# A change to a kernel

A Trainium2 kernel in Tile for eight cores. Each change is traced through the code before it is run; then its result is given, and at the end why.

## The inputs

From the reference program:

~~~python
kernel_name = 'mk_flamingo_gated_d1_seqx_r4_59e8da'
~~~

The reference program's inputs, by name, type and shape, before any split over the cores:

~~~text
x: bfloat16 [4, 512, 512]
fside_BxS2xS2_0: bfloat16 [4, 512, 512]
ctx_1024: bfloat16 [4, 512, 256]
g_xattn: bfloat16 [1]
g_ffn: bfloat16 [1]
L0_ffn_gate_w: bfloat16 [16, 512]
L0_ffn_w_gate: bfloat16 [16, 512, 352]
L0_ffn_w_up: bfloat16 [16, 512, 352]
L0_ffn_w_down: bfloat16 [16, 352, 512]
L0_ffn_ws_gate: bfloat16 [512, 704]
L0_ffn_ws_up: bfloat16 [512, 704]
L0_ffn_ws_down: bfloat16 [704, 512]
~~~

## The kernel

This version passes the check below. Parts that the changes do not touch are left out, as marked.

~~~python
import concourse.bass as bass
from concourse import mybir
from concourse.libnrt import ArmIdentity, get_dma_mask_from_physical
F32 = mybir.dt.float32
BF = mybir.dt.bfloat16
F16 = mybir.dt.float16
I32 = mybir.dt.int32
U32 = mybir.dt.uint32
U16 = mybir.dt.uint16
ALU = mybir.AluOpType
AF = mybir.ActivationFunctionType
AX = mybir.AxisListType
E = mybir.EngineType
GROUPS = [list(range(8))]
CORES = ("core_a", "core_b", "hbm")
PAIRS = ("core_a", "core_b")
EPS = 1e-6
LN_EPS = 1e-5
MAGIC = 1536.0
BIG = 2048.0
ROWS = 2304
MCH = [(0, 128), (128, 128), (256, 96)]
SCH = [(0, 128), (128, 128), (256, 128), (384, 128), (512, 128), (640, 64)]
def input_shard_spec():
    return {
        "x": (PAIRS, "hbm", None),
        "fside_BxS2xS2_0": (PAIRS, None, None),
        "ctx_1024": (PAIRS, None, None),
        "L0_ffn_w_gate": (CORES, None, None),
        "L0_ffn_w_up": (CORES, None, None),
        "L0_ffn_w_down": (CORES, None, None),
    }
def kernel(tc, ins, outs):
    nc = tc.nc
    V, S, G, T = nc.vector, nc.scalar, nc.gpsimd, nc.tensor
# ... lines 36 to 38 left out
    def after(ins_, *events):
        for e in events:
            tc.add_manual_dep(
                ins_.ins, e.ins.name,
                mybir.DependencyInfo(mybir.DependencyClass.Sync, mybir.DependencyReason.DATA),
                reason="load order",
            )
        return ins_
    with (
# ... lines 48 to 51 left out
        tc.psum_pool(name="ps", bufs=7) as pp,
        tc.psum_pool(name="fin", bufs=1) as fp,
        tc.manual_schedule(engines={E.PE, E.Activation, E.DVE, E.Pool, E.SP}),
    ):
        def st(shape, dt=F32, name=None, pool=None, **k):
            return (pool or sp).tile(shape, dt, name=name, **k)
        def ps(shape, dt=F32):
            return pp.tile(shape, dt, name="ps", tag="ps")
        def fl(t):
            return t[:].rearrange("p a b -> p (a b)")
# ... lines 62 to 79 left out
        xg = nc.dram_tensor("xg", [2560, 514], U16)
        wt = nc.dram_tensor("wt", [2560, 16], F16)
        yp = nc.dram_tensor("yp", [ROWS, 512], BF)
        e255d = nc.dram_tensor("e255d", [16, 512], BF)
# ... lines 84 to 86 left out
        m_all = st([128, 8, 32], F16, "m_all")
        parts = [st([128, 8, 256], BF, f"parts{q}") for q in range(4)]
        fin_all = [st([128, 8, 256], BF, f"fin_all{q}") for q in range(4)]
        zero = st([128, 1056], BF, "zero", cp)
        V.memset(zero[:, 0:512], 0.0)
# ... lines 92 to 94 left out
        def table(f):
            S.activation(warm[:], lneps[:], f)
# ... lines 97 to 106 left out
        V.tensor_scalar(out=id32[:], in0=iota_f[:], scalar1=col[:], scalar2=None, op0=ALU.is_equal)
        idb = st([128, 128], BF, "idb", cp)
        V.tensor_copy(idb[:], id32[:])
        id16 = st([128, 128], F16, "id16", cp)
        S.copy(id16[:], id32[:])
        hot = fp.tile([128, 512], F32, name="hot")
        def heat(n, cols=512):
            for _ in range(n):
                T.matmul(hot[:, 0:cols], zero[:, 0:128], zero[:, 0:cols], start=True, stop=True)
        heat(6)
        cc_ctx = tc.collective(
            replica_groups=GROUPS, sems=22,
            shared_outs=[amx_all[:], ama_all[:], wq[:], xg[:, :], wt[:, :], m_all[:], e255d[:, :]]
            + [t[:] for t in parts] + [t[:] for t in fin_all],
        )
        with cc_ctx as cc:
            sems = cc.sems
            def send(i, dst, src, **kind):
                return cc.remote_dma_broadcast_einops(dst, src, remote_sem=sems[i], **kind)
            def bcast(i, dst, src, **kind):
                inc = send(i, dst, src, **kind)
                return cc.wait_inc(sems[i], inc, acquire=[dst])
            def stats(src, j, mv):
                b6 = rp.tile([128, 6], F32, name="b6")
                V.bn_stats(out=b6[:], in_=src)
                V.bn_aggr(out=mv[:, j], in_=b6[:])
            def rowbc(colt, n, b=None, lo=0):
                b = b or ps([128, n, 128])
                for c in range(n):
                    T.transpose(b[:, lo + c], colt[:, lo + c:lo + c + 1].broadcast_to([128, 128]), id32[:])
                return b
# ... lines 138 to 159 left out
            def iota_part(i):
                G.tensor_scalar(out=iotaL[:, 32 * i:32 * i + 32], in0=iota_i[:, 32 * i:32 * i + 32].unsqueeze(2).broadcast_to([128, 32, 16]), scalar1=-BIG, scalar2=None, op0=ALU.add)
            iota_part(0)
            mv = st([128, 2, 2], F32, "mv")
# ... lines 164 to 184 left out
            V.tensor_tensor(out=ta[:, 0], in0=aw[:, 0], in1=aw[:, 1], op=ALU.max)
            V.tensor_reduce(out=amx[:, 0], in_=pT[0][:], axis=AX.X, op=ALU.max, apply_absolute_value=True)
            V.tensor_reduce(out=amx[:, 1], in_=pT[1][:], axis=AX.X, op=ALU.max, apply_absolute_value=True)
            got1 = bcast(0, amx_all[:], fl(amx), repeat="R p f -> S p R f")
            G.memset(zero[:, 512:1056], 0.0)
# ... lines 190 to 196 left out
            def colmax_t(t, n):
                p = ps([128, n, 128], BF)
                for c in range(n):
                    T.transpose(p[:, c], t[:, c * 128:(c + 1) * 128], idb[:])
                return p
            def colmax(p, n, name):
                m = st([128, n], F32, name + "m")
                V.tensor_reduce(out=m[:], in_=p[:], axis=AX.X, op=ALU.max, apply_absolute_value=True)
                m1 = st([128, n], F32, name + "m1")
                V.tensor_scalar(out=m1[:], in0=m[:], scalar1=EPS, scalar2=None, op0=ALU.max)
                r = st([128, n], F32, name + "r")
                V.reciprocal(r[:], m1[:])
                return r
# ... lines 210 to 221 left out
            for o in range(2):
                for c in range(4):
                    T.transpose(dp[:, o, c * 128:(c + 1) * 128], dw_sb[:, c, o * 128:(o + 1) * 128], idb[:])
            S.copy(dwT[:], dp[:])
            x1 = st([128, 2, 512], F32, "x1")
            adw, qb = [x1[:, o].bitcast(BF).rearrange("p (a b) -> p a b", a=4) for o in range(2)]
            heat(6)
            cdm = st([128, 2], F32, "cdm")
            def cd_max(o):
                V.tensor_reduce(out=cdm[:, o:o + 1], in_=dwT[:, o], axis=AX.X, op=ALU.max, apply_absolute_value=True)
            wsg = st([128, 4, 704], BF, "wsg", wp)
            sg_in = ins["L0_ffn_ws_gate"].rearrange("(c p) i -> p c i", p=128)
# ... lines 234 to 238 left out
            def load_expert(k, got=None):
                a = st([128, 4, 352], BF, f"wg{k}", wp)
                ld = nc.sync.dma_start(out=a[:], in_=ins["L0_ffn_w_gate"][k].rearrange("(c p) i -> p c i", p=128))
                if got is not None:
                    after(ld, got)
                b = st([128, 4, 352], BF, f"wu{k}", wp)
                nc.sync.dma_start(out=b[:], in_=ins["L0_ffn_w_up"][k].rearrange("(c p) i -> p c i", p=128))
                c = st([128, 3, 512], BF, f"wd{k}", wp)
                nc.sync.dma_start(out=c[:, 0:2], in_=ins["L0_ffn_w_down"][k, 0:256].rearrange("(c p) h -> p c h", p=128))
                nc.sync.dma_start(out=c[0:96, 2], in_=ins["L0_ffn_w_down"][k, 256:352])
                wg.append(a); wu.append(b); wd.append(c)
            load_expert(0)
            def smooth(mx, n, wr, name):
                pm = mx
                q = st([128, n], F32, name + "q")
                V.scalar_tensor_tensor(out=q[:], in0=pm[:], scalar=EPS, in1=wr[:], op0=ALU.max, op1=ALU.mult)
                s = st([128, n], F32, name + "s")
                S.activation(s[:], q[:], AF.Sqrt)
                s2 = st([128, n], F32, name + "s2")
                V.tensor_scalar(out=s2[:], in0=s[:], scalar1=EPS, scalar2=None, op0=ALU.max)
                r = st([128, n], F32, name + "r")
                V.reciprocal(r[:], s2[:])
                return s2, r
# ... lines 262 to 270 left out
            def scales(rm, sc, inv):
                V.tensor_scalar(out=sc, in0=rm, scalar1=EPS, scalar2=1.0 / 127.0, op0=ALU.max, op1=ALU.mult)
                V.reciprocal(inv, sc)
            def rowmax(mag, row, acc, n):
                junk = rp.tile([128, n], BF, name=f"junk{n}")
                V.tensor_tensor_reduce(out=junk[:], in0=mag, in1=row, scale=1.0, scalar=0.0, op0=ALU.mult, op1=ALU.max, accum_out=acc)
            def quant(src, inv, nk, eng=None):
                q = rp.tile([128, nk * 128], F16, name=f"q{nk}{eng is V}")
                if eng is V:
                    V.tensor_scalar(out=q[:], in0=src, scalar1=inv, scalar2=MAGIC, op0=ALU.mult, op1=ALU.add)
                else:
                    S.activation(q[:], src, AF.Copy, scale=inv, bias=MAGIC)
                p = ps([128, nk, 128], F16)
                for k in range(nk):
                    T.transpose(p[:, k], q[:, k * 128:(k + 1) * 128], id16[:])
                return p
            def evac(eng, dst, p):
                if eng is S:
                    S.activation(dst, p[:], AF.Copy, bias=-MAGIC)
                else:
                    V.tensor_scalar(out=dst, in0=p[:], scalar1=-MAGIC, scalar2=None, op0=ALU.add)
            ws = st([128, 2, 512], F32, "ws")
            xs = st([128, 2, 512], F32, "xs")
# ... lines 294 to 305 left out
            def mine(t, i):
                return t[:, bass.ds(par + 2 * i, 1)].rearrange("p o d -> p (o d)")
            def w_max(i):
                rowmax(mine(aw, i), fl(sb), w1_(wm, i), 512)
            def x_max(j):
                rowmax(ax[:, j], fl(rb), w1_(xm, j), 512)
            def sc_(rm, sc):
                V.tensor_scalar(out=sc, in0=rm, scalar1=EPS, scalar2=1.0 / 127.0, op0=ALU.max, op1=ALU.mult)
# ... lines 314 to 335 left out
            for arm in tc.SwitchCoreId([E.Pool], n=128):
# ... lines 337 to 339 left out
                back = get_dma_mask_from_physical(to.phys, arm.pa.phys)
                cc.remote_dma(wq[:, 1], wq[:, 0], remote_sem=sems[4], pid=to.pnc, routing_id=to.rid, dma_engine_mask=mask)
                gotp = cc.wait_inc(sems[4], bin(back).count("1"), acquire=[wq[:, 1]])
            xscb_p = rowbc(xsc, 2)
            xscb = st([128, 256], F32, "xscb")
# ... lines 345 to 349 left out
            table(AF.Silu)
            tg = st([128, 2], F32, "tg", cp)
            S.activation(tg[:], gx_sb[:], AF.Tanh)
            evac(V, xq(1), px1)
            evac(V, xq(0), px0)
# ... lines 355 to 372 left out
            def hid(o, i):
                V.scalar_tensor_tensor(out=hs[:, o, i], in0=hp[o, i][:], scalar=w1_(scales_of(o), i), in1=xscb[:], op0=ALU.mult, op1=ALU.mult)
                if i == 0:
                    S.activation(sg[:, o], hs[:, o, 0], AF.Silu)
            def unit(o):
                V.tensor_tensor(out=aT[:, o], in0=sg[:, o], in1=hs[:, o, 1], op=ALU.mult)
            def unit_max(o):
                V.tensor_reduce(out=ama[:, o:o + 1], in_=aT[:, o], axis=AX.X, op=ALU.max, apply_absolute_value=True)
            hid(0, 0)
            hid(1, 0)
# ... lines 383 to 395 left out
            for j in range(2):
                for c in range(4):
                    T.transpose(pxT[:, j, c], x_sb[:, j, c * 128:(c + 1) * 128], idb[:])
            table(AF.Sqrt)
            S.copy(gwT[:], pg[:])
            S.copy(xT, pxT[:])
            tmp3 = st([128, 4, 16], F32, "tmp3")
            def split3(eng, src, pieces, n, last=None):
                t = tmp3[:, 0:n]
                eng.tensor_copy(pieces[:, :, 0], src[:])
                eng.tensor_tensor(out=t, in0=src[:], in1=pieces[:, :, 0], op=ALU.subtract)
                eng.tensor_copy(pieces[:, :, 1], t)
                (last or eng).tensor_tensor(out=pieces[:, :, 2], in0=t, in1=pieces[:, :, 1], op=ALU.subtract)
            def sum3(out_, p):
                V.tensor_reduce(out=out_[:], in_=p[:].rearrange("p a s e -> p a e s"), axis=AX.X, op=ALU.add)
            gw3 = st([128, 4, 3, 16], BF, "gw3")
            split3(G, gwT, gw3, 4)
# ... lines 413 to 417 left out
            load_expert(1, gotp)
            wsd = st([128, 6, 512], BF, "wsd", wp)
            after(nc.sync.dma_start(out=wsd[:, 0:5], in_=ins["L0_ffn_ws_down"][0:640].rearrange("(c p) h -> p c h", p=128)), got2)
            nc.sync.dma_start(out=wsd[0:64, 5], in_=ins["L0_ffn_ws_down"][640:704])
            nc.sync.dma_start(out=xg[1024:1280].rearrange("(p j) d -> p (j d)", j=2), in_=zero[:, 0:1028].bitcast(U16))
            nc.sync.dma_start(out=wt[1024:1280].rearrange("(p j) d -> p (j d)", j=2), in_=zero[:, 0:32].bitcast(F16))
            yz = yp[:, :].rearrange("(q p j) d -> p q (j d)", p=128, j=2)
            def zero_rows(q0, q1):
                return nc.sync.dma_start(out=yz[:, q0:q1], in_=zero[:, 0:1024].unsqueeze(1).broadcast_to([128, q1 - q0, 1024]))
# ... lines 427 to 448 left out
            def ints(c):
                V.tensor_scalar(out=qb[:, c], in0=qd[:, c], scalar1=-MAGIC, scalar2=None, op0=ALU.add)
            def row_max(p, m):
                V.tensor_reduce(out=m, in_=p[:], axis=AX.X, op=ALU.max, apply_absolute_value=True)
            sp_ = rowbc(s3, 2)
            sp2 = rowbc(s3, 2)
            def ds_max(c):
                rowmax(adw[:, c], fl(sp_), dm[:, c:c + 1], 256)
            def sc_inv(c0, c1):
                sc_(dm[:, c0:c1], dsc[:, c0:c1])
                return lambda: V.reciprocal(dinv[:, c0:c1], dsc[:, c0:c1])
# ... lines 460 to 481 left out
            inv()
            V.tensor_scalar(out=dst[:], in0=dsc[:], scalar1=tg[:, 0:1], scalar2=None, op0=ALU.mult)
            row_max(pa_[1], am[:, 1:2])
            V.tensor_tensor(out=gs_[:], in0=gwT[:], in1=dst[:].unsqueeze(2).broadcast_to([128, 4, 16]), op=ALU.mult)
            dscb_p = rowbc(dst, 4)
            dscb = st([128, 512], F32, "dscb")
            qs = [qd[:, c] for c in range(4)] + [rp.tile([128, 256], F16, name="qa") for c in range(2)]
            tq = [ps([128, 2, 256], F16) for c in range(3)]
            def quant_q(n, eng):
                src, inv_ = (wsn[:, n], dinv[:, n:n + 1]) if n < 4 else (pa_[n - 4][:], ainv[:, n - 4:n - 3])
                if eng is V:
                    V.tensor_scalar(out=qs[n], in0=src, scalar1=inv_, scalar2=MAGIC, op0=ALU.mult, op1=ALU.add)
                else:
                    S.activation(qs[n], src, AF.Copy, scale=inv_, bias=MAGIC)
            def turn_q(n):
                for k in range(2):
                    T.transpose(tq[n // 2][:, k, (n % 2) * 128:(n % 2) * 128 + 128], qs[n][:, k * 128:(k + 1) * 128], id16[:])
# ... lines 499 to 532 left out
            ex = st([128, 2, 18], F32, "ex")
            rs2 = st([128, 2, 1], F32, "rs2")
            nb = st([128, 2], F32, "nb")
            hrs = st([128, 2], F32, "hrs")
            xb = st([128, 2, 512], BF, "xb")
            xcb = st([128, 2, 512], BF, "xcb")
            sq = st([128, 2, 512], BF, "sq")
            sum1 = st([128, 2], F32, "sum1")
# ... lines 541 to 555 left out
            def centered(j, lo=0, hi=512):
                V.scalar_tensor_tensor(out=xcb[:, j, lo:hi], in0=t1[:, j, lo:hi], scalar=mean[:, j:j + 1], in1=x_sb[:, j, lo:hi], op0=ALU.subtract, op1=ALU.add)
            def mean_x1(j):
                V.tensor_scalar(out=mean[:, j:j + 1], in0=sum1[:, j:j + 1], scalar1=1.0 / 512.0, scalar2=mv[:, j, 0:1], op0=ALU.mult, op1=ALU.add)
            def gather_x(j, lo=0, hi=512):
                return send(3, xg[1280 * j:1280 * j + 1024, lo:hi].rearrange("(r p) d -> r p d", r=8), xcb[:, j, lo:hi].bitcast(U16), repeat="R p f -> S R p f", local_sem=sems[14])
            V.scalar_tensor_tensor(out=t1[:, 0], in0=yp_[0][:], scalar=asc[:, 0:1], in1=dscb[:], op0=ALU.mult, op1=ALU.mult, accum_out=sum1[:, 0:1])
            S.activation(t1[:, 1], yp_[1][:], AF.Copy, scale=asc[:, 1:2])
# ... lines 564 to 573 left out
            for j in range(2):
                V.scalar_tensor_tensor(out=lg[:, j], in0=lg[:, j], scalar=asc[:, j:j + 1], in1=lgx[:, j], op0=ALU.mult, op1=ALU.add)
            centered(0, 256, 512)
            for j in range(2):
# ... lines 578 to 580 left out
            for e in range(2):
                V.tensor_tensor(out=o12[:, e], in0=iota_f[:, 0:16].unsqueeze(1).broadcast_to([128, 2, 16]), in1=i8[:, :, e:e + 1].broadcast_to([128, 2, 16]), op=ALU.is_equal)
            V.tensor_tensor(out=own[:], in0=o12[:, 0], in1=o12[:, 1], op=ALU.add)
            bcast(2, m_all[:], fl(own), repeat="R p f -> S p R f")
            inc += gather_x(0, 256, 512)
            def row_scale(j):
                S.activation(sd2[:, j:j + 1], var[:, j:j + 1], AF.Sqrt, bias=lneps[:], scale=1.0 / 512.0)
                V.reciprocal(rs2[:, j], sd2[:, j:j + 1])
            def normed(j):
                S.activation(xb[:, j], xcb[:, j], AF.Copy, scale=rs2[:, j])
                p = ps([128, 4, 128], BF)
                for c in range(4):
                    T.transpose(p[:, c], xb[:, j, c * 128:(c + 1) * 128], idb[:])
                return p
            V.tensor_copy(lgm[:, :, 16:18], m8[:, :, 0:2])
            S.activation(sq[:, 0], xcb[:, 0], AF.Square, accum_out=var[:, 0:1])
            row_scale(0)
            S.activation(sq[:, 1], t1[:, 1], AF.Copy, accum_out=sum1[:, 1:2])
# ... lines 599 to 607 left out
            pxb0 = normed(0)
            S.activation(sq[:, 1], xcb[:, 1], AF.Square, accum_out=var[:, 1:2])
            cnt = st([32, 1], F16, "cnt")
            ge = st([128, 2, 16], F32, "ge")
            lo = st([128, 2, 16], F16, "lo")
            R = st([128, 2, 16, 2], F16, "R")
            L = st([128, 2, 128, 16], F16, "L")
# ... lines 615 to 619 left out
            pcnt = ps([32, 1])
            T.matmul(pcnt[:], Mkf, ones[:, 0:1], start=True, stop=True)
            pos = ps([128, 2, 16])
            T.matmul(fl(pos), utri[:], Mkf, start=True, stop=False)
            T.matmul(fl(pos), nbig[:], Mkf, start=False, stop=False)
            V.tensor_copy(cnt[:], pcnt[:])
            T.matmul(fl(pos), cnt[:].broadcast_to([32, 128]), ut32[:], start=False, stop=True)
            heat(1)
            V.tensor_scalar(out=ge[:], in0=pos[:], scalar1=128.0 - BIG, scalar2=None, op0=ALU.is_ge)
            V.scalar_tensor_tensor(out=lo[:], in0=ge[:], scalar=-128.0, in1=pos[:], op0=ALU.mult, op1=ALU.add)
            row_scale(1)
            hc = S.copy(hiT[:, :, 0:128], pxb0[:])
            after(zero_rows(5, 7), hc)
            inc += send(3, xg[:, 512:514].rearrange("(j q) d -> j q d", j=2)[:, 0:1024].rearrange("j (r p) d -> r p j d", r=8), rs2[:].bitcast(U16), repeat="R p j f -> S R p j f", local_sem=sems[14])
            G.tensor_tensor(out=R[:, :, :, 1], in0=vc[:].unsqueeze(1).broadcast_to([128, 2, 16]), in1=ge[:], op=ALU.mult)
            G.tensor_tensor(out=R[:, :, :, 0], in0=vc[:].unsqueeze(1).broadcast_to([128, 2, 16]), in1=R[:, :, :, 1], op=ALU.subtract)
            pi_ = ps([128, 2, 32, 2])
            pi = [pi_[:, k] for k in range(2)]
            def slots(k, i):
                V.tensor_tensor(out=L[:, k, :, i:i + 8], in0=iotaL[:, :, i:i + 8], in1=lo[:, k, i:i + 8].unsqueeze(1).broadcast_to([128, 128, 8]), op=ALU.is_equal)
# ... lines 640 to 642 left out
            def locate(k, lo_=0, hi_=16):
                for i in range(lo_, hi_):
                    T.matmul(pi[k], L[:, k, :, i], R[:, k, i].unsqueeze(1).broadcast_to([128, 32, 2]), start=(i == 0), stop=(i == 15))
            def index(k):
                V.tensor_scalar(out=idx[:, k], in0=pi[k][:, 0], scalar1=1024.0, scalar2=None, op0=ALU.add)
            def rows(k):
                V.scalar_tensor_tensor(out=spare[:, k], in0=pi[k][:, 0], scalar=0.0, in1=dump[:], op0=ALU.is_equal, op1=ALU.mult)
                V.scalar_tensor_tensor(out=row[:, k], in0=pi[k][:, 0], scalar=1024.0, in1=spare[:, k], op0=ALU.add, op1=ALU.add)
            def gather(k, *hhs):
                for hh in hhs or (0, 1):
                    last_gather[0] = G.indirect_dma_start(out=xe[:, k, hh], out_offset=None, in_=xg[:, :],
                                         in_offset=bass.IndirectOffsetOnAxis(ap=idx[:, k, hh:hh + 1], axis=0))
            aS = st([128, 6, 256], BF, "aS")
            wvb = st([128, 2, 80], BF, "wvb")
            G.memset(wvb[:], 0.0)
            def up_mm(wt, xT, o, n, p=None):
                p = p if p is not None else ps([128, 256])
                for k in range(4):
                    T.matmul(p[0:n], wt[:, k, o:o + n], xT[:, k], start=(k == 0), stop=(k == 3))
                return p
            def up_act(dst, pgt, put, n):
                gs = rp.tile([128, 256], F32, name="gs")
                S.activation(gs[0:n], pgt[0:n], AF.Silu)
                V.tensor_tensor(out=dst, in0=gs[0:n], in1=put[0:n], op=ALU.mult)
            def up_half(wt, o, n, j, p):
                t = slice(j * 128, j * 128 + 128)
                for k in range(4):
                    T.matmul(p[0:n, t], wt[:, k, o:o + n], hiT[:, k, t], start=(k == 0), stop=(k == 3))
            def up_piece(wt_g, wt_u, xT, dst, o, n):
                up_act(dst, up_mm(wt_g, xT, o, n), up_mm(wt_u, xT, o, n), n)
            def shared(m):
                o, n = SCH[m]
                up_piece(wsg, wsu, hiT, aS[0:n, m], o, n)
            def weigh(k):
                for hh in (1, 0):
                    G.indirect_dma_start(out=xw[:, k, hh], out_offset=None, in_=wt[:, :],
                                         in_offset=bass.IndirectOffsetOnAxis(ap=idx[:, k, hh:hh + 1], axis=0))
            sh = [ps([128, 2, 256]) for m in range(2)]
            up_half(wsg, 0, 128, 0, sh[0][:, 0])
            up_half(wsu, 0, 128, 0, sh[0][:, 1])
            locate(0, 0, 8)
            pxb1 = normed(1)
            locate(0, 8, 16)
            slots(1, 0)
            index(0)
            V.tensor_copy(hiT[:, :, 128:256], pxb1[:])
            table(AF.Silu)
            V.tensor_scalar(out=hrs[:], in0=rs2[:, :, 0], scalar1=0.5, scalar2=None, op0=ALU.mult)
            V.scalar_tensor_tensor(out=nb[:], in0=m8[:, :, 0], scalar=-1.0, in1=hrs[:], op0=ALU.mult, op1=ALU.mult)
            for j in range(2):
                S.activation(th[:, j], lgm[:, j], AF.Tanh, bias=nb[:, j:j + 1], scale=hrs[:, j:j + 1])
            up_half(wsg, 128, 128, 0, sh[1][:, 0])
            up_half(wsu, 128, 128, 0, sh[1][:, 1])
            for m in range(2):
                up_half(wsg, 128 * m, 128, 1, sh[m][:, 0])
                up_half(wsu, 128 * m, 128, 1, sh[m][:, 1])
            slots(1, 8)
            locate(1)
            cc.wait_inc(sems[3], inc, acquire=[xg[:, :]])
            gather(0)
            rz = st([128, 2], F32, "rz")
            w12 = st([128, 2, 2, 16], F32, "w12")
            wown = st([128, 2, 16], F16, "wown")
            ew = st([128, 2, 2], F32, "ew")
            V.tensor_scalar(out=ex[:], in0=th[:], scalar1=-1.0, scalar2=1.0, op0=ALU.mult, op1=ALU.add)
            V.reciprocal(ex[:], ex[:])
            V.scalar_tensor_tensor(out=fl(ex), in0=fl(th), scalar=1.0, in1=fl(ex), op0=ALU.add, op1=ALU.mult)
            V.tensor_reduce(out=z[:], in_=ex[:, :, 0:16], axis=AX.X, op=ALU.add)
            up_act(aS[:, 0], sh[0][:, 0], sh[0][:, 1], 128)
            index(1)
            gather(1, 0)
            after(zero_rows(7, 9), last_gather[0])
            V.reciprocal(rz[:], z[:])
            V.tensor_tensor(out=ew[:], in0=ex[:, :, 16:18], in1=rz[:].unsqueeze(2).broadcast_to([128, 2, 2]), op=ALU.mult)
            for e in range(2):
                G.tensor_tensor(out=w12[:, e], in0=o12[:, e], in1=ew[:, :, e:e + 1].broadcast_to([128, 2, 16]), op=ALU.mult)
            G.tensor_tensor(out=wown[:], in0=w12[:, 0], in1=w12[:, 1], op=ALU.add)
            incw = send(15, wt[:, :].rearrange("(j q) d -> j q d", j=2)[:, 0:1024].rearrange("j (r p) d -> r p j d", r=8), wown[:], repeat="R p j f -> S R p j f")
            gather(1, 1)
            cc.wait_inc(sems[15], incw, acquire=[wt[:, :]])
            for k in range(2):
                weigh(k)
            sh += [ps([128, 2, 256])]
            up_mm(wsg, hiT, 256, 128, sh[2][:, 0])
            up_half(wsu, 256, 128, 1, sh[2][:, 1])
            xeT = st([128, 2, 4, 256], BF, "xeT")
            aE = st([128, 2, 3, 256], BF, "aE")
            eo = st([128, 2, 2, 512], BF, "eo")
            e255 = st([128, 2, 512], BF, "e255")
            wsl = st([128, 2, 2], F32, "wsl")
            def scale(k, hh):
                rows_ = xe[:, k, hh, 0:512].bitcast(BF)
                V.tensor_scalar(out=rows_, in0=rows_, scalar1=xe[:, k, hh, 512:514].bitcast(F32), scalar2=None, op0=ALU.mult)
            def turn(k, hh, eng):
                p = ps([128, 4, 128], BF)
                for c in range(4):
                    T.transpose(p[:, c], xe[:, k, hh, c * 128:(c + 1) * 128].bitcast(BF), idb[:])
                if eng is S:
                    S.copy(xeT[:, k, :, hh * 128:(hh + 1) * 128], p[:])
                else:
                    V.tensor_copy(xeT[:, k, :, hh * 128:(hh + 1) * 128], p[:])
            def slot_w(k):
                V.tensor_copy(wsl[:, k], xw[:, k, :, bass.ds(pid * 2 + k, 1)])
            def gate_up(k, m):
                o, n = MCH[m]
                up_piece(wg[k], wu[k], xeT[:, k], aE[0:n, k, m], o, n)
            def down_e(k, hh):
                p = ps([128, 512])
                for m, (o, n) in enumerate(MCH):
                    T.matmul(p[:], aE[0:n, k, m, hh * 128:(hh + 1) * 128], wd[k][0:n, m], start=(m == 0), stop=(m == 2))
                if hh:
                    S.activation(eo[:, k, 1], p[:], AF.Copy, scale=wsl[:, k, 1:2])
                else:
                    V.tensor_scalar(out=eo[:, k, 0], in0=p[:], scalar1=wsl[:, k, 0:1], scalar2=None, op0=ALU.mult)
                return p
            def scatter(k):
                prev = None
                for hh in (1, 0):
                    sc = G.indirect_dma_start(out=yp[:, :], out_offset=bass.IndirectOffsetOnAxis(ap=row[:, k, hh:hh + 1], axis=0),
                                              in_=eo[:, k, hh], in_offset=None, **({"compute_op": ALU.add} if k == 1 else {}))
                    if prev is not None:
                        tc.declare_no_dep(sc.ins, prev.ins, reason="rows of one expert are distinct")
                    prev = sc
            def half_mm(p, w, o, n, hh, x=0):
                t = slice(hh * 128, hh * 128 + 128)
                for k in range(4):
                    T.matmul(p[0:n, t], w[:, k, o:o + n], xeT[:, x, k, t], start=(k == 0), stop=(k == 3))
            ep = [ps([128, 2, 256]) for m in range(2)]
            early = [(t[:, 0], t[:, 1]) for t in ep]
            r00 = xe[:, 0, 0, 0:512].bitcast(BF)
            p00 = [ps([128, 2, 128], BF) for h in range(2)]
            for h in range(2):
                V.tensor_scalar(out=r00[:, 256 * h:256 * h + 256], in0=r00[:, 256 * h:256 * h + 256], scalar1=xe[:, 0, 0, 512:514].bitcast(F32), scalar2=None, op0=ALU.mult)
                for c in range(2 * h, 2 * h + 2):
                    T.transpose(p00[h][:, c - 2 * h], r00[:, c * 128:(c + 1) * 128], idb[:])
            up_half(wsu, 256, 128, 0, sh[2][:, 1])
            V.tensor_copy(xeT[:, 0, 0:2, 0:128], p00[0][:])
            V.tensor_copy(xeT[:, 0, 2:4, 0:128], p00[1][:])
            scale(0, 1)
            half_mm(early[0][0], wg[0], *MCH[0], 0)
            half_mm(early[0][1], wu[0], *MCH[0], 0)
            turn(0, 1, V)
            up_act(aS[:, 1], sh[1][:, 0], sh[1][:, 1], 128)
            half_mm(early[1][0], wg[0], *MCH[1], 0)
            half_mm(early[1][1], wu[0], *MCH[1], 0)
            for m in range(2):
                for p, w in zip(early[m], (wg[0], wu[0])):
                    half_mm(p, w, *MCH[m], 1)
                if m == 0:
                    scale(1, 0)
                up_act(aE[:, 0, m], *early[m], 128)
            scale(1, 1)
            gate_up(0, 2)
            turn(1, 0, S)
            turn(1, 1, V)
            slot_w(0)
            rows(0)
            pA = down_e(0, 1)
            down_e(0, 0)
            scatter(0)
            up_act(aS[:, 2], sh[2][:, 0], sh[2][:, 1], 128)
            rows(1)
            gate_up(1, 0)
            gate_up(1, 1)
            S.copy(e255[96:128, 0], pA[96:128])
            slot_w(1)
            pB = {(hh, c): ps([128, 256]) for hh in (1, 0) for c in range(2)}
            o2, n2 = MCH[2]
            g2, u2, s2b = ps([128, 256]), ps([128, 256]), st([128, 256], F32, "s2b")
            def part(hh, *ms):
                for m in ms:
                    o, n = MCH[m]
                    for c in range(2):
                        T.matmul(pB[hh, c][:], aE[0:n, 1, m, hh * 128:(hh + 1) * 128], wd[1][0:n, m, c * 256:(c + 1) * 256], start=(m == 0), stop=(m == 2))
            def act2(hh):
                t = slice(hh * 128, hh * 128 + 128)
                S.activation(s2b[0:n2, t], g2[0:n2, t], AF.Silu)
            def mul2(hh):
                t = slice(hh * 128, hh * 128 + 128)
                V.tensor_tensor(out=aE[0:n2, 1, 2, t], in0=s2b[0:n2, t], in1=u2[0:n2, t], op=ALU.mult)
            def scaled(hh):
                S.activation(eo[:, 1, hh, 0:256], pB[hh, 0][:], AF.Copy, scale=wsl[:, 1, hh:hh + 1])
                V.tensor_scalar(out=eo[:, 1, hh, 256:512], in0=pB[hh, 1][:], scalar1=wsl[:, 1, hh:hh + 1], scalar2=None, op0=ALU.mult)
            half_mm(g2, wg[1], o2, n2, 1, 1)
            half_mm(u2, wu[1], o2, n2, 1, 1)
            act2(1)
            mul2(1)
            part(1, 0, 1)
            half_mm(g2, wg[1], o2, n2, 0, 1)
            act2(0)
            part(1, 2)
            scaled(1)
            half_mm(u2, wu[1], o2, n2, 0, 1)
            mul2(0)
            part(0, 0, 1, 2)
            scaled(0)
            for c in range(2):
                S.copy(e255[96:128, 1, c * 256:(c + 1) * 256], pB[1, c][96:128])
            scatter(1)
            Mm = st([128, 8, 32], F16, "Mm")
            V.tensor_tensor(out=Mm[:], in0=m_all[:], in1=prevm[:, bass.ds(pid * 8, 8)].unsqueeze(2).broadcast_to([128, 8, 32]), op=ALU.mult)
            ms = st([128, 16], F32, "ms")
            V.tensor_reduce(out=ms[:], in_=Mm[:].rearrange("p r (j e) -> p e r j", j=2), axis=AX.XY, op=ALU.add)
            msh = st([128, 16], F16, "msh")
            V.tensor_copy(msh[:], ms[:])
            for m in (3, 4, 5):
                shared(m)
            pe = ps([128, 2, 16])
            for j in range(2):
                T.matmul(pe[:, j], ones[:], msh[:], start=True, stop=False)
                if j == 1:
                    T.matmul(pe[:, j], ones[:], own[:, 0], start=False, stop=False)
                T.matmul(pe[:, j], utri[:], own[:, j], start=False, stop=True)
            V.scalar_tensor_tensor(out=wvb[:, :, 64:80], in0=pe[:], scalar=256.0, in1=wown[:], op0=ALU.is_ge, op1=ALU.mult)
            inc5 = send(5, e255d[:, :].rearrange("(r k) d -> r (k d)", k=2).unsqueeze(0), e255[127:128].rearrange("p k d -> p (k d)"), repeat="R p f -> S p R f")
            quarters = [(j, h) for j in range(2) for h in range(2)]
            G.tensor_tensor(out=x1[:, 0], in0=t1[:, 0], in1=x_sb[:, 0], op=ALU.add)
            def exchange(q, lo=0, hi=128, sem=None):
                j, h = quarters[q]
                src = yp[1280 * j:1280 * j + 1024, 256 * h:256 * h + 256].rearrange("(s p) f -> s p f", p=128)[:, lo:hi]
                return send(sem or 6 + q, parts[q][lo:hi], src, rearrange="R S p f -> S p R f", local_sem=sems[14])
            inc6 = [exchange(0), exchange(1), 0, 0, 0]
            inc2 = exchange(2, 0, 64)
            cc.wait_inc(sems[5], inc5, acquire=[e255d[:, :]])
            nc.sync.dma_start(out=wsd[64:80, 5], in_=e255d[:, :])
            fin = [ps([128, 256]) for q in range(4)]
            def down(q):
                j, h = quarters[q]
                cs = slice(256 * h, 256 * h + 256)
                for m in range(5):
                    T.matmul(fin[q][:], aS[:, m, j * 128:(j + 1) * 128], wsd[:, m, cs], start=(m == 0), stop=False)
            def late(q):
                j, h = quarters[q]
                T.matmul(fin[q][:], aS[0:80, 5, j * 128:(j + 1) * 128], wsd[0:80, 5, 256 * h:256 * h + 256], start=False, stop=False)
            down(0)
            pv = ps([80, 2, 128], BF)
            for j in range(2):
                T.transpose(pv[:, j], wvb[:, j], idb[:])
            V.tensor_copy(aS[64:80, 5].rearrange("p (j t) -> p j t", j=2), pv[64:80])
            V.tensor_tensor(out=x1[:, 1], in0=t1[:, 1], in1=x_sb[:, 1], op=ALU.add)
            down(1)
            for q in range(2):
                late(q)
            rows_all = slice(0, 128)
            def presum(q, n, t):
                V.tensor_tensor(out=parts[q][t, 2 * n - 8:n], in0=parts[q][t, 2 * n - 8:n], in1=parts[q][t, n:8], op=ALU.add)
            def combine(q, n, t):
                for r in range(n):
                    T.matmul(fin[q][t], idb[t, t], parts[q][t, r], start=False, stop=(r == n - 1))
            def arrive(q, t):
                second = q == 3 and t.start
                cc.wait_inc(sems[21 if second else 6 + q], inc6[4 if second else q], acquire=[parts[q][t]])
            def finish(q, t):
                j, h = quarters[q]
                V.scalar_tensor_tensor(out=fin_all[q][t, 0], in0=fin[q][t], scalar=tg[t, 1:2], in1=x1[t, j, 256 * h:256 * h + 256], op0=ALU.mult, op1=ALU.add)
            def rest(i):
                if i == 0:
                    inc6[2] = inc2 + exchange(2, 64, 128)
                    inc6[3] = exchange(3, 0, 64)
                else:
                    inc6[4] = exchange(3, 64, 128, 21)
            def pieces(q, k, mask):
                if (q, k) == (1, 1) and bin(mask).count("1") == 8:
                    return [(64, 80), (80, 96), (96, 112), (112, 120), (120, 128)]
                return [(64 * k, 64 * k + 64)]
            def deliver(*qs):
                for arm in tc.SwitchCoreId([E.Pool, E.SP], n=128):
                    me = arm.logical % 8
                    base = arm.logical - me
                    dst0 = ArmIdentity(phys[base], n=128).pa
                    sent = 0
                    if qs[0] == 0 and not me:
                        for i in range(2):
                            rest(i)
                    for q in qs:
                        j, h = quarters[q]
                        for k in range(2):
                            sem = sems[10 + q] if k == 0 else sems[16 + q]
                            half = slice(64 * k, 64 * k + 64)
                            if me:
                                mask = get_dma_mask_from_physical(arm.pa.phys, dst0.phys)
                                for lo, hi in pieces(q, k, mask):
                                    sent += bin(mask).count("1")
                                    cc.remote_dma(fin_all[q][lo:hi, me], fin_all[q][lo:hi, 0], remote_sem=sem, pid=dst0.pnc, routing_id=dst0.rid, dma_engine_mask=mask, local_sem=sems[20])
                            else:
                                masks = [get_dma_mask_from_physical(ArmIdentity(phys[base + i], n=128).pa.phys, arm.pa.phys) for i in range(1, 8)]
                                cc.wait_inc(sem, sum(bin(m).count("1") * len(pieces(q, k, m)) for m in masks), acquire=[fin_all[q][half]])
                                nc.sync.dma_start(out=out[:].rearrange("b (r j p) d -> j p (b r) d", r=2, j=2)[j, half, :, 256 * h:256 * h + 256], in_=fin_all[q][half])
                        if me and q < 2:
                            rest(q)
                    if me:
                        cc.wait_inc(sems[20], sent, acquire_for_writing=[fin_all[q][:] for q in qs], block_collective=qs[-1] == 3)
            def whole(q, n, t=rows_all):
                arrive(q, t)
                presum(q, n, t)
                combine(q, n, t)
                finish(q, t)
            whole(0, 6)
            down(2)
            late(2)
            whole(1, 6)
            deliver(0, 1)
            down(3)
            late(3)
            whole(2, 6)
            top, bottom = slice(0, 64), slice(64, 128)
            arrive(3, top)
            presum(3, 6, top)
            combine(3, 6, top)
            arrive(3, bottom)
            presum(3, 6, bottom)
            finish(3, top)
            combine(3, 6, bottom)
            finish(3, bottom)
            deliver(2, 3)
            cc.wait_inc(sems[14], 10 * G.remote_dma_broadcast_local_sem_inc, acquire_for_writing=[yp[:, :], xcb[:], rs2[:]], block_collective=True)
~~~

## The check

Each version is built for the chip and then run in the instruction-level simulator with its race detector on. The run must end, and the outputs must be finite and agree with the reference within bounds. A version can fail by a data race, a semaphore race, a deadlock, NaN or inf, wrong values, a read of memory that it has not written, or a refusal by the build. The simulator fills memory that was never written with NaN and refuses most reads of bytes that still belong to an earlier tile. Tile gives a tile its slot at its first write; tiles of one tag take their slots in the order in which the code first writes them, while other ready work may be reordered; a deadlock over slots is found when the kernel is built.

## Change 1, to the kernel above

~~~diff
--- before.py
+++ after.py
@@ -866,6 +866,7 @@
             cc.wait_inc(sems[5], inc5, acquire=[e255d[:, :]])
             nc.sync.dma_start(out=wsd[64:80, 5], in_=e255d[:, :])
             fin = [ps([128, 256]) for q in range(4)]
+            low = {t: ps([128, 256]) for t in (0, 64)}
             def down(q):
                 j, h = quarters[q]
                 cs = slice(256 * h, 256 * h + 256)
@@ -873,7 +874,7 @@
                     T.matmul(fin[q][:], aS[:, m, j * 128:(j + 1) * 128], wsd[:, m, cs], start=(m == 0), stop=False)
             def late(q):
                 j, h = quarters[q]
-                T.matmul(fin[q][:], aS[0:80, 5, j * 128:(j + 1) * 128], wsd[0:80, 5, 256 * h:256 * h + 256], start=False, stop=False)
+                T.matmul(fin[q][:], aS[0:80, 5, j * 128:(j + 1) * 128], wsd[0:80, 5, 256 * h:256 * h + 256], start=False, stop=(q == 3))
             down(0)
             pv = ps([80, 2, 128], BF)
             for j in range(2):
@@ -887,19 +888,21 @@
             def presum(q, n, t):
                 V.tensor_tensor(out=parts[q][t, 2 * n - 8:n], in0=parts[q][t, 2 * n - 8:n], in1=parts[q][t, n:8], op=ALU.add)
             def combine(q, n, t):
+                acc = low[t.start] if q == 3 else fin[q]
                 for r in range(n):
-                    T.matmul(fin[q][t], idb[t, t], parts[q][t, r], start=False, stop=(r == n - 1))
+                    T.matmul(acc[t], idb[t, t], parts[q][t, r], start=(q == 3 and r == 0), stop=(r == n - 1))
             def arrive(q, t):
                 second = q == 3 and t.start
                 cc.wait_inc(sems[21 if second else 6 + q], inc6[4 if second else q], acquire=[parts[q][t]])
             def finish(q, t):
                 j, h = quarters[q]
-                V.scalar_tensor_tensor(out=fin_all[q][t, 0], in0=fin[q][t], scalar=tg[t, 1:2], in1=x1[t, j, 256 * h:256 * h + 256], op0=ALU.mult, op1=ALU.add)
+                V.scalar_tensor_tensor(out=fin_all[q][t, 0], in0=(low[t.start] if q == 3 else fin[q])[t], scalar=tg[t, 1:2], in1=x1[t, j, 256 * h:256 * h + 256], op0=ALU.mult, op1=ALU.add)
             def rest(i):
                 if i == 0:
                     inc6[2] = inc2 + exchange(2, 64, 128)
-                    inc6[3] = exchange(3, 0, 64)
+                    inc6[3] = exchange(3, 0, 32)
                 else:
+                    inc6[3] = 2 * exchange(3, 32, 64)
                     inc6[4] = exchange(3, 64, 128, 21)
             def pieces(q, k, mask):
                 if (q, k) == (1, 1) and bin(mask).count("1") == 8:
@@ -944,7 +947,12 @@
             deliver(0, 1)
             down(3)
             late(3)
-            whole(2, 6)
+            arrive(2, rows_all)
+            presum(2, 6, rows_all)
+            combine(2, 6, rows_all)
+            x13 = x1[:, 1, 256:512]
+            V.scalar_tensor_tensor(out=x13, in0=fin[3][:], scalar=tg[:, 1:2], in1=x13, op0=ALU.mult, op1=ALU.add)
+            finish(2, rows_all)
             top, bottom = slice(0, 64), slice(64, 128)
             arrive(3, top)
             presum(3, 6, top)
~~~

### Trace

1. The hunks in order.
 - Hunk 1 adds `low`, two `[128, 256]` F32 tiles of the tag `ps` (pool `pp`, 7 slots).
 - Hunk 2 gives `late(3)` `stop=True`.
 - Hunk 3 sends `combine` and `finish` of q 3 to `low[t.start]`, with `start` at r 0. In `rest`, it splits `exchange(3, 0, 64)` into rows 0..32 at `rest(0)` and rows 32..64 at `rest(1)`, both on sems[9], with `inc6[3] = 2 * exchange(3, 32, 64)`.
 - Hunk 4 opens `whole(2, 6)` into its parts and inserts an in-place write of `x1[:, 1, 256:512]` from `fin[3]`.

2. Slots of `ps`. Is there room for two more tiles? A slot is given at first write, so the order in the tail is fin[0] (`down(0)`), pv, fin[1], fin[2], fin[3], low[0], low[64]. That is seven tiles for seven slots. Even if none of them were released, low[64] takes the seventh. What came before (`shared` tiles, `pe`) is read by `up_act` and by the `wvb` write, both ahead in the code and not dependent on the tail. pv also frees after its copy, and fin[0] after `finish(0)`. No slot cycle forms.

3. PSUM groups. fin[3] receives m = 0..4 from `down(3)`, with start at m 0, then `late(3)` with `stop=(q == 3)` true. The group closes with all six terms. fin[0..2] keep `stop=False` in `late`, and `combine` with `start=(q == 3 and r == 0)` is False for them, so they accumulate as before. low[0] gets r = 0..5 on partitions 0..63, starting at r 0 and stopping at r 5. low[64] gets the same on partitions 64..127. The Trainium skill's PSUM page says that `first_mm` clears the whole bank on the written quadrants. Each low tile has its own bank, so neither group clears the other or fin[3].
 Unwritten halves of low are never read, because `finish` takes `low[t.start][t]`, the same 64 partitions.

4. Operands of the inserted instruction: `V.scalar_tensor_tensor(out=x13, in0=fin[3][:], scalar=tg[:, 1:2], in1=x13, ...)`. It has one PSUM tensor input, one SBUF tensor and an SBUF pointer scalar, all starting at partition 0. Output and in1 are the same bytes at the same positions, so each element is read and written at one address. `finish(3, t)` has the same form, with low in PSUM.

5. Values. quarters[3] = (1, 1), so x13 is exactly `x1[t, 1, 256:512]`. x13 becomes tg*(shared part) + x1, and `finish(3)` then adds tg*(sum of parts). That equals the former tg*(fin) + x1. `finish(2)` reads `x1[:, 1, 0:256]`, which x13 does not touch. x1[:, 1] was completed by the `x1[:, 1]` add after pv, earlier on VectorE. presum for n = 6 adds parts 6, 7 into 4, 5, and `combine` takes 0..5. Values hold.

6. The arrival semaphore. sems[9] (6 + 3) receives exchange(3, 0, 32) and exchange(3, 32, 64), two equal-shaped sends. `arrive(3, top)` waits for `inc6[3]`. Is that Python number right after all arms are traced? Arm me = 0 runs `rest(0)` and `rest(1)` at its head. An arm with me > 0 runs `rest(0)` after q 0 and `rest(1)` after q 1. In each arm the last assignment is `2 * exchange(3, 32, 64)`, an assignment and not an accumulation, so 128 arms leave it at two increments. `exchange(2, 0, 64)` plus `exchange(2, 64, 128)` on sems[8] has the same pattern. The wait needs both sends, so rows 0..63 of parts[3] are complete. The bottom half stays on sems[21]. This closes.

7. The sends' other semaphore. `exchange` passes `local_sem=sems[14]` on every call, so the split adds one local completion. The only printed wait on it is the last line, `cc.wait_inc(sems[14], 10 * G.remote_dma_broadcast_local_sem_inc, acquire_for_writing=[yp[:, :], xcb[:], rs2[:]], block_collective=True)`, which no hunk alters.
 Count before the change: exchange(0), exchange(1), exchange(2, 0, 64), exchange(2, 64, 128), exchange(3, 0, 64) and exchange(3, 64, 128) make 6. The rs2 send makes 7, and `gather_x(0, 256, 512)` makes 8. That call is written `inc +=`, so an earlier send that set `inc` is in left-out lines. The other columns of xcb[:, 0] and the rows of xcb[:, 1] also have to be sent, since `xg` is acquired whole afterwards. Two such sends in left-out lines give exactly 10, the constant of the passing code.

8. Count after: exchange(0), exchange(1), two for q 2, and three for q 3 (0..32, 32..64, 64..128) make 7. With the other 4 that is 11 sends. Every core takes one arm, and each arm issues both `rest` calls, so each core issues 11. The wait asks for 10 increments out of 11.

9. Does some other wait force the eleventh to be complete before the last wait? The receiving waits on sems[8], [9] and [21] order the arrival of data from the peers into this core. They say nothing of this core's own sends having completed. The waits on sems[20] cover the `fin_all` sends only. So any 10 of the 11 local completions can satisfy the final wait. The Trainium skill's DMA page states that completion is not in issue order and that nothing orders DMAs across the 16 engines. It also warns that with several DMAs in flight on one semaphore, a later one's increments may fill the count for an earlier one. Here that means the wait may pass while one read of `yp` still runs, with its increment unordered with the wait and with the end of the collective.

10. Could this appear as a hang or as wrong data first? The threshold is lower than the supply, so nothing blocks. The outputs do not depend on that last wait, since `out` is written from fin_all under sems[10..13] and [16..19]. yp is not written after the wait. The consequence is therefore in the accounting of the semaphore.

11. Weighing. Slots, PSUM groups, the in-place add and the sems[9] count all close. What remains is the uncounted eleventh send on sems[14], certain on every core and every schedule: the last wait is for 10 increments where 11 can meet it. The forecast is a semaphore race at the final wait. A refusal by the builder over the same count is a lesser possibility.

Verdict before the run: it fails with a semaphore race (chance of passing: 5 in 100).

### Result

The version failed with a semaphore race.

~~~text
concourse.bass_interp.WorkerRaceCondition: Worker process crashed during simulation: 1 (exit code 1)
Worker 1 raised bass_rust.SemaphoreRace: Pool (I-6960) waits for semaphore $115 collective_14_88 >= 160, which can be met by Pool (I-936) (incremented it to 16), Pool (I-950) (incremented it to 32), Pool (I-961) (incremented it to 48), Pool (I-1002) (incremented it to 64), Pool (I-1399) (incremented it to 80), Pool (I-1400) (incremented it to 96), Pool (I-1401) (incremented it to 112), Pool (I-1504) (incremented it to 128), Pool (I-1505) (incremented it to 144), Pool (I-1506) (incremented it to 160) and also by Pool (I-950) (incremented it to 32), Pool (I-961) (incremented it to 48), Pool (I-1 [cut]
~~~

## Trying a fix

Steps 7 to 9 of the trace found this fault: the split of exchange(3, 0, 64) makes eleven sends with local_sem=sems[14], while the last wait asks for ten. The message's >= 160 is 10 times 16, and its alternative list (cut) takes the increments from I-950 on, leaving out I-936.

~~~diff
--- before.py
+++ after.py
@@ -964,3 +964,3 @@
             finish(3, bottom)
             deliver(2, 3)
-            cc.wait_inc(sems[14], 10 * G.remote_dma_broadcast_local_sem_inc, acquire_for_writing=[yp[:, :], xcb[:], rs2[:]], block_collective=True)
+            cc.wait_inc(sems[14], 11 * G.remote_dma_broadcast_local_sem_inc, acquire_for_writing=[yp[:, :], xcb[:], rs2[:]], block_collective=True)
~~~

With eleven increments asked for and eleven sent on each core, only the full set meets the wait, so no send is left uncounted. A count too high would deadlock, but the message names ten increments for 160 and at least one more. The sends on sems[9] are both counted by 2 * exchange(3, 32, 64). The remaining risk is a second fault hidden behind this one, in the arms' differing order of announcements. Chance of passing: 84 in 100.

The patched version passed the check.

The run confirms that a wait for all eleven closes the race, with both halves of the split kept; the patched version was not run on a chip. The patch cures the fault and gives up no part of the change. The forecast says the message "names ten increments for 160 and at least one more": its printed part names ten, and the eleventh follows from the second set, which leaves out the first send. No other printed wait counts sems[14].

## Why change 1 failed

The rule is the check's own, shown by its message: a wait for a count must not be reachable by different sets of increments. An increment that the wait does not count is safe when it is ordered after the wait, or after the increments that the wait counts; here one of the eleven is left over and nothing orders it after either. The DMA page agrees, since an intermediate count does not tell which transfers have landed. Before the change the wait asked for the full total, so only one set could meet it.

After this wait the printed code touches none of `yp`, `xcb` or `rs2`, so no printed access would be harmed by an early pass. On sems[14] the end of the kernel waits only for announced counts, and none announced the eleventh, so its increment may land late; what that would do on a chip is not shown.

The trace in hindsight. Steps 7 to 9 decided it, and they hold. The two sends beyond the printed ones were inferred there from the constant 10; the message and the pass with 11 bear the total out. The pass also settles, for the simulator, the doubts over the fin[3] and low groups, the in-place x13 and `2 * exchange(3, 32, 64)` on sems[9], since the patched version leaves all of them as the change made them.

To carry over. When a send is split in two, recount every semaphore it increments, the sender's local one as well as the receiver's, and compare the new total with each wait on it, whether its count is a constant or is computed.
